# A change to a kernel

A Trainium2 kernel in Tile for eight cores. Each change is traced through the code before it is run; then its result is given, and at the end why.

## The inputs

From the reference program:

~~~python
kernel_name = 'mk_adj_resnorm_d1_adj_r2_c1aaba'
~~~

The reference program's inputs, by name, type and shape, before any split over the cores:

~~~text
x: bfloat16 [32, 256, 64]
adj: bfloat16 [32, 256, 256]
L0_gnn_W_pre: bfloat16 [128, 64]
L0_gnn_b_pre: bfloat16 [64]
L0_gnn_W_post: bfloat16 [832, 64]
L0_gnn_b_post: bfloat16 [64]
~~~

## The kernel

This version passes the check below. Lines that stand in the diff are not repeated here, as marked.

~~~python
# ... lines 1 to 8 stand in the diff
BF = mybir.dt.bfloat16
F32 = mybir.dt.float32
I16 = mybir.dt.int16
# ... lines 12 to 20 stand in the diff
CS = 2.0 ** -8 * (1 - 2.0 ** -7)
C0 = 32768.0 + 9.0
BIG = 1.0e9
AVG = 4.86
EPS = 1e-5
def input_shard_spec():
    return {
        "x": (("core_a", "core_b", "hbm"), None, None),
        "adj": (("core_a", "core_b", "hbm"), None, None),
    }
def kernel(tc, ins, outs):
    nc = tc.nc
    x, adj = ins["x"], ins["adj"]
# ... lines 34 to 50 stand in the diff
        for j in range(128):
            sel[g2 * 64 + j % 64, g2, j] = 1.0 if j < 64 else -1.0
    selt = nc.inline_tensor(sel.reshape(128, 256), name="sel")
# ... lines 54 to 367 stand in the diff
~~~

## The check

Each version is built for the chip and then run in the instruction-level simulator with its race detector on. The run must end, and the outputs must be finite and agree with the reference within bounds. A version can fail by a data race, a semaphore race, a deadlock, NaN or inf, wrong values, a read of memory that it has not written, or a refusal by the build. The simulator fills memory that was never written with NaN and refuses most reads of bytes that still belong to an earlier tile. Tile gives a tile its slot at its first write; tiles of one tag take their slots in the order in which the code first writes them, while other ready work may be reordered; a deadlock over slots is found when the kernel is built. The race detector takes semaphore waits and drains, with what follows from them, as order. Queue order serves between TensorE's matmuls and transposes, except in the row-tile case below; on another engine it does not order a compute instruction's write after an earlier compute instruction's read, whatever the distance. It also counts as data races, when nothing orders them, two engines on one PSUM bank and 32-partition quadrant, reads included; two matmuls from different row tiles of one tiling mode into one bank and quadrant; and two Pool instructions in which different Q7 cores both read or both write the same 16 partitions, the cores being counted from each operand's start partition. A wait on an engine's compute instruction covers its earlier compute instructions. Most reads of SBUF or PSUM bytes last written under another tensor's name are refused, padding included.

## Change 1, to the kernel above

~~~diff
--- before.py
+++ after.py
@@ -1,8 +1,6 @@
 import numpy as np
 import ml_dtypes
-import concourse.tile as tile
 from concourse import mybir
-from concourse.kernels.custom_comms.mesh import tile_mesh_allgather_device
 ALU = mybir.AluOpType
 ACT = mybir.ActivationFunctionType
 AX = mybir.AxisListType
@@ -12,9 +10,9 @@
 U16 = mybir.dt.uint16
 U32 = mybir.dt.uint32
 G, N, D = 4, 256, 64
-BS, NQ, QP = 13, 5, 6
-VP = 4 * BS * QP
-RP = 66
+BS, NQ, NJ = 13, 5, 4
+NB = NQ * NJ
+SW = 80
 KEXP = 19
 F0 = 25
 LEAD = 1.0625
@@ -34,17 +32,15 @@
     wpre, bpre = ins["L0_gnn_W_pre"], ins["L0_gnn_b_pre"]
     wpost, bpost = ins["L0_gnn_W_post"], ins["L0_gnn_b_post"]
     out = outs[0]
-    cb = np.zeros((128, 128 + 128 + VP + 128), np.float32)
+    NR = BS * NB
+    cb = np.zeros((128, 128 + 128 + NR + 128), np.float32)
     cb[:, 0:128] = np.eye(128)
     cb[:, 128:256] = -np.eye(128)
-    cb[:, 256:256 + VP] = np.tile(np.repeat(np.arange(BS - 1, -1, -1), QP), 4)[None, :]
+    cb[:, 256:256 + NR] = np.repeat(np.arange(BS - 1, -1, -1), NB)[None, :]
     ic = np.eye(64) - 1.0 / 64
-    cb[0:64, 256 + VP:256 + VP + 64] = ic
-    cb[64:128, 256 + VP + 64:256 + VP + 128] = ic
-    mk = np.zeros((128, NQ), np.float32)
-    for p in range(128):
-        mk[p, (p % 64) % NQ] = 1.0
-    mkt = nc.inline_tensor(mk, name="mk")
+    for h in range(2):
+        cb[64 * h:64 * h + 64, 256 + NR:320 + NR] = ic
+        cb[64 * h:64 * h + 64, 320 + NR:] = np.eye(64)
     cbt = nc.inline_tensor(cb.astype(ml_dtypes.bfloat16), name="cb")
     sel = np.zeros((128, 2, 128), np.float32)
     for g2 in range(2):
@@ -54,314 +50,365 @@
     with (
         tc.tile_pool(name="sb", bufs=1) as sb,
         tc.tile_pool(name="wk", bufs=2) as wk,
-        tc.psum_pool(name="ps", bufs=4) as psp,
+        tc.psum_pool(name="ps", bufs=2) as psp,
+        tc.psum_pool(name="gp", bufs=1) as gpp,
         tc.psum_pool(name="sp", bufs=2) as spp,
     ):
         def ps(shape, dtype=F32):
             return psp.tile(shape, dtype, name="ps", tag="ps", uniquify=True)
+        gp = nc.gpsimd
         xs = sb.tile([128, 2, G, D], BF, name="xs")
-        for t in range(2):
-            (nc.sync if t == 0 else nc.scalar).dma_start(out=xs[:, t], in_=x[:, :, :].rearrange("g (p t) c -> t p g c", t=2)[t])
+        xv = x[:, :, :].rearrange("g (t p) c -> t p g c", t=2)
+        nc.sync.dma_start(out=xs[:, 0], in_=xv[0])
+        nc.scalar.dma_start(out=xs[:, 1], in_=xv[1])
         cs = sb.tile([128, cb.shape[1]], BF, name="cs")
-        nc.scalar.dma_start(out=cs[:], in_=cbt[:, :])
-        bd1 = sb.tile([128, 128], BF, name="bd1")
-        bd2 = sb.tile([128, 128], BF, name="bd2")
-        nc.vector.memset(bd2[:], 0.0)
-        nc.vector.memset(bd1[:], 0.0)
-        for h in range(2):
-            r = slice(64 * h, 64 * h + 64)
-            nc.gpsimd.dma_start(out=bd2[r, r], in_=wpre[64:128, :])
+        nc.scalar.dma_start(out=cs[:, 0:128], in_=cbt[:, 0:128])
+        wp2 = sb.tile([128, 2, D], BF, name="wp2")
+        nc.sync.dma_start(out=wp2[:, 0], in_=wpre[:, :])
+        nc.sync.dma_start(out=wp2[0:64, 1], in_=wpre[64:128, :])
+        w1p_ = [wp2[0:64, 0], wp2[64:128, 1]]
+        w2p_ = [wp2[0:64, 1], wp2[64:128, 0]]
+        nc.scalar.dma_start(out=wp2[64:128, 1], in_=wpre[0:64, :])
         As = sb.tile([128, G, 2, N], BF, name="As")
         for g in range(G):
             eng = nc.sync if g % 2 == 0 else nc.scalar
-            eng.dma_start(out=As[:, g], in_=adj[g, :, :].rearrange("(p t) m -> p t m", t=2))
-        for h in range(2):
-            r = slice(64 * h, 64 * h + 64)
-            nc.gpsimd.dma_start(out=bd1[r, r], in_=wpre[0:64, :])
+            eng.dma_start(out=As[:, g], in_=adj[g, :, :].rearrange("(t p) m -> p t m", t=2))
+        nc.sync.dma_start(out=cs[:, 128:], in_=cbt[:, 128:])
+        wview = wpost[64:832, :].rearrange("(s p) c -> p s c", s=3)
+        w3 = sb.tile([64, 3, 3, D], BF, name="w3")
+        for st in range(3):
+            nc.sync.dma_start(out=w3[:, st], in_=wview[64 * st:64 * st + 64])
         wa = sb.tile([128, 3, D], BF, name="wa")
-        nc.sync.dma_start(out=wa[:], in_=wpost[64:832, :].rearrange("(s p) c -> p s c", s=3)[64:192])
+        nc.sync.dma_start(out=wa[:], in_=wview[64:192])
         wb = sb.tile([128, 3, D], BF, name="wb")
-        wview = wpost[64:832, :].rearrange("(s p) c -> p s c", s=3)
         nc.sync.dma_start(out=wb[0:64], in_=wview[0:64])
         nc.sync.dma_start(out=wb[64:128], in_=wview[192:256])
-        w3 = sb.tile([64, 3, 3, D], BF, name="w3")
-        for st in range(3):
-            nc.gpsimd.dma_start(out=w3[:, st], in_=wview[64 * st:64 * st + 64])
         wx = sb.tile([64, D], BF, name="wx")
-        nc.gpsimd.dma_start(out=wx[:], in_=wpost[0:64, :])
-        w1 = sb.tile([64, D], BF, name="w1")
-        nc.gpsimd.dma_start(out=w1[:], in_=wpre[0:64, :])
-        bpc = sb.tile([64, 1], BF, name="bpc")
-        nc.gpsimd.dma_start(out=bpc[:], in_=bpre[:].rearrange("(d o) -> d o", o=1))
-        bpr = sb.tile([128, 128], BF, name="bpr")
+        nc.sync.dma_start(out=wx[:], in_=wpost[0:64, :])
+        bpr = sb.tile([128, D], BF, name="bpr")
+        bpo = sb.tile([1, D], BF, name="bpo")
         nc.vector.memset(bpr[:], 0.0)
         for h in range(2):
-            nc.gpsimd.dma_start(out=bpr[0:1, 64 * h:64 * h + 64], in_=bpre[:].rearrange("(o d) -> o d", o=1))
-        bpo = sb.tile([1, D], BF, name="bpo")
-        nc.gpsimd.dma_start(out=bpo[:], in_=bpost[:].rearrange("(o d) -> o d", o=1))
+            nc.sync.dma_start(out=bpr[64 * h:64 * h + 1, :], in_=bpre[:].rearrange("(o d) -> o d", o=1))
+        nc.sync.dma_start(out=bpo[:], in_=bpost[:].rearrange("(o d) -> o d", o=1))
+        bpc = sb.tile([64, 1], BF, name="bpc")
+        nc.sync.dma_start(out=bpc[:], in_=bpre[:].rearrange("(d o) -> d o", o=1))
         sels = sb.tile([128, 2, 128], F32, name="sels")
-        nc.gpsimd.dma_start(out=sels[:], in_=selt[:, :].rearrange("p (a b) -> p a b", a=2))
+        nc.sync.dma_start(out=sels[:], in_=selt[:, :].rearrange("p (a b) -> p a b", a=2))
         ident = cs[:, 0:128]
         nident = cs[:, 128:256]
-        rconst = cs[:, 256:256 + VP]
-        icp = [cs[:, 256 + VP + 64 * h:256 + VP + 64 * h + 64] for h in range(2)]
+        rconst = cs[:, 256:256 + NR]
+        epsc = sb.tile([128, 1], F32, name="epsc")
+        nc.vector.memset(epsc[:], EPS)
+        warm = sb.tile([128, 1], F32, name="warm")
+        nc.scalar.activation(out=warm[:], in_=epsc[:], func=ACT.Ln, bias=1.0)
+        A1 = sb.tile([128, G, 2, NJ, 2, SW], BF, name="A1")
+        W = sb.tile([128, 2, 2, NJ, 2, SW], BF, name="W")
+        V5 = sb.tile([128, 2, NJ, 66], BF, name="V5")
+        V6 = sb.tile([128, 2, BS, NJ, NQ], BF, name="V6")
+        VS = sb.tile([128, 2, G, 130], BF, name="VS")
+        xT = sb.tile([128, 2, N], BF, name="xT")
+        nc.vector.memset(A1[:].rearrange("p g t j c w -> p (g t j c) w")[:, :, 64:].bitcast(U32), 0)
+        gp.memset(W[:].rearrange("p a d j c w -> p (a d j c) w")[:, :, 64:].bitcast(U32), 0)
+        nc.vector.memset(V6[:].rearrange("p a i j q -> p a (i j q)")[:, :, (BS - 1) * NB:], 0.0)
+        nc.vector.memset(V5[:, :, :, 64:], 0.0)
         ones = sb.tile([128, 128], BF, name="ones")
         nc.vector.memset(ones[:], 1.0)
         sgn = sb.tile([128, 1], F32, name="sgn")
         nc.vector.memset(sgn[0:64], -BIG)
         nc.vector.memset(sgn[64:128], BIG)
-        epsc = sb.tile([128, 1], F32, name="epsc")
-        nc.vector.memset(epsc[:], EPS)
-        W = sb.tile([128, 2, 2, 2, 4, RP], BF, name="W")
-        mks = sb.tile([128, NQ], F32, name="mks")
-        nc.gpsimd.dma_start(out=mks[:], in_=mkt[:, :])
-        VS = sb.tile([128, 2, G, 130], BF, name="VS")
-        nc.gpsimd.memset(VS[:, :, :, 128:130], 1.0)
-        V5 = sb.tile([128, 2, 4, RP], BF, name="V5")
-        nc.gpsimd.memset(V5[:, :, :, 64:], 0.0)
-        V6 = sb.tile([128, 2, 4, BS, QP], BF, name="V6")
-        nc.gpsimd.memset(V6[:].rearrange("k a r i q -> k (a r i q)").bitcast(U32), 0)
-        xT = sb.tile([128, 2, N], BF, name="xT")
+        gp.memset(VS[:, :, :, 128:130], 1.0)
+        bd2 = sb.tile([128, 128], BF, name="bd2")
+        gp.memset(bd2[:], 0.0)
         pt = ps([128, 2, 2, 128], BF)
-        for pr in range(2):
-            for t in range(2):
+        for t in range(2):
+            for pr in range(2):
                 nc.tensor.transpose(pt[:, pr, t, :], xs[:, t, 2 * pr:2 * pr + 2, :], ident)
-        nc.vector.tensor_copy(out=xT[:].rearrange("k r (p t) -> k r t p", t=2), in_=pt[:])
-        vps = [ps([128, 4, 64]) for _ in range(2)]
+        nc.vector.tensor_copy(out=xT[:].bitcast(U32), in_=pt[:].rearrange("k r t p -> k r (t p)").bitcast(U32))
+        vps = ps([128, 2, NJ, 64])
+        for g2 in range(2):
+            r = slice(64 * g2, 64 * g2 + 64)
+            for pr in range(2):
+                nc.tensor.matmul(vps[r, pr].rearrange("k j m -> k (j m)"), lhsT=w2p_[g2], rhs=xT[r, pr, :], start=True, stop=True)
+        v4 = vps[:, :, :, 0:60].rearrange("k a j (i q) -> k a i j q", q=NQ)
+        nc.vector.tensor_copy(out=V6[:, 0, 0:BS - 1], in_=v4[:, 0])
+        nc.scalar.activation(out=V6[:, 1, 0:BS - 1], in_=v4[:, 1], func=ACT.Copy)
+        nc.vector.tensor_copy(out=V6[:, :, BS - 1, :, 0:4], in_=vps[:, :, :, 60:64])
+        rk = gpp.tile([128, 2, 512], F32, name="rk", tag="gp")
+        for pr in range(2):
+            nc.tensor.matmul(rk[:, pr, 0:NR], lhsT=ident, rhs=rconst, start=True, stop=False)
+        V8 = V6[:].rearrange("k a i j q -> k a (i j q)")
+        for s in range(1, BS):
+            w_ = (BS - s) * NB
+            e = wk.tile([128, 2, w_], BF, name="cmp%d" % s, tag="cmp", bufs=6)
+            nc.vector.tensor_tensor(out=e[:], in0=V8[:, :, s * NB:], in1=V8[:, :, 0:w_], op=ALU.is_ge)
+            for pr in range(2):
+                nc.tensor.matmul(rk[:, pr, s * NB:NR], lhsT=ident, rhs=e[:, pr], start=False, stop=False)
+                nc.tensor.matmul(rk[:, pr, 0:w_], lhsT=nident, rhs=e[:, pr], start=False, stop=(s == BS - 1))
         mab = sb.tile([128, 2], F32, name="mab")
-        for pr in range(2):
-            nc.tensor.matmul(vps[pr][:].rearrange("k r j -> k (r j)"), lhsT=bd2[:], rhs=xT[:, pr, :], start=True, stop=True)
-            nc.vector.tensor_reduce(out=mab[:, pr:pr + 1], in_=vps[pr][:], axis=AX.XY, op=ALU.max, apply_absolute_value=True)
+        nc.vector.tensor_reduce(out=mab[:], in_=vps[:], axis=AX.XY, op=ALU.max, apply_absolute_value=True)
         nc.vector.tensor_scalar(out=mab[:], in0=mab[:], scalar1=1e-30, scalar2=LEAD / CS, op0=ALU.max, op1=ALU.mult)
         rsc = sb.tile([128, 2], F32, name="rsc")
         nc.vector.reciprocal(out=rsc[:], in_=mab[:])
-        nc.vector.tensor_scalar(out=V5[:, 0, :, 0:64], in0=vps[0][:], scalar1=rsc[:, 0:1], scalar2=None, op0=ALU.mult)
-        nc.scalar.activation(out=V5[:, 1, :, 0:64], in_=vps[1][:], func=ACT.Copy, scale=rsc[:, 1:2])
-        for pr in range(2):
-            nc.vector.tensor_copy(out=V6[:, pr, :, :, 0:NQ], in_=V5[:, pr, :, 0:BS * NQ].rearrange("k r (i q) -> k r i q", q=NQ))
-        rk = [ps([128, 4, BS * QP]) for _ in range(2)]
-        for pr in range(2):
-            nc.tensor.matmul(rk[pr][:].rearrange("k r f -> k (r f)"), lhsT=ident, rhs=rconst, start=True, stop=False)
-        V8 = V6[:].rearrange("k a r i q -> k (a r) (i q)")
-        for s in range(1, BS):
-            w_ = (BS - s) * QP
-            e = wk.tile([128, 8, w_], BF, name="cmp%d" % s, tag="cmp", bufs=4)
-            nc.vector.tensor_tensor(out=e[:], in0=V8[:, :, s * QP:], in1=V8[:, :, 0:w_], op=ALU.is_ge)
-            for pr in range(2):
-                eo = e[:, 4 * pr:4 * pr + 4, :]
-                nc.tensor.matmul(rk[pr][:, :, s * QP:], lhsT=ident, rhs=eo, start=False, stop=False)
-                nc.tensor.matmul(rk[pr][:, :, 0:w_], lhsT=nident, rhs=eo, start=False, stop=(s == BS - 1))
+        for pr in range(2):
+            nc.scalar.activation(out=V5[:, pr, :, 0:64], in_=vps[:, pr], func=ACT.Copy, scale=rsc[:, pr:pr + 1])
+        AM = sb.tile([128, G * NQ, N], BF, name="AM")
+        def build_a1(g, eng):
+            src = As[:, g].rearrange("p t (j w) -> p (t j) w", j=NJ).unsqueeze(2).to_broadcast([128, 2 * NJ, 2, 64])
+            eng.tensor_scalar(out=A1[:, g].rearrange("p t j c w -> p (t j) c w")[:, :, :, 0:64], in0=src,
+                              scalar1=0.0, scalar2=LEAD, op0=ALU.is_gt, op1=ALU.mult)
+        def am_tile(u0, u1, eng):
+            am = spp.tile([128, u1 - u0, 2, 128], BF, name="am", tag="S")
+            for u in range(u0, u1):
+                g, kt = divmod(u, NQ)
+                for t in range(2):
+                    src = A1[:, g, t].rearrange("p j c w -> p (j c w)").rearrange("p (k q) -> p q k", q=NQ)[:, kt]
+                    nc.tensor.transpose(am[:, u - u0, t, :], src, ident)
+            for a in range(u0, u1, 4):
+                b = min(a + 4, u1)
+                src, dst = am[:, a - u0:b - u0].rearrange("k u t p -> k (u t p)"), AM[:, a:b].rearrange("k u n -> k (u n)")
+                if (a // 4) % 2 == eng:
+                    nc.vector.tensor_copy(out=dst.bitcast(U32), in_=src.bitcast(U32))
+                else:
+                    nc.scalar.activation(out=dst, in_=src, func=ACT.Copy)
+        for g in range(G):
+            build_a1(g, nc.vector)
+        am_tile(0, 8, 1)
+        am_tile(8, 16, 1)
+        am_tile(16, 20, 1)
         step = float(KEXP * 128)
         top = float((F0 + KEXP * (BS - 1)) * 128)
         bot = float(F0 * 128)
-        Wm = sb.tile([128, 2, NQ, 4, 2, 128], BF, name="Wm")
-        for pr in range(2):
-            rin = rk[pr][:].rearrange("k r (i q) -> k r i q", q=QP)[:, :, :, 0:NQ]
-            def nat(a):
-                return a[:, :, 0:BS * NQ].rearrange("k r (i q) -> k r i q", q=NQ)
-            pm = wk.tile([128, 2, 4, RP], BF, name="pm", tag="pm")
-            nc.gpsimd.memset(pm[:, :, :, 64:], 0.0)
-            nc.vector.tensor_scalar(out=nat(pm[:, 0].bitcast(I16)), in0=rin, scalar1=step, scalar2=bot, op0=ALU.mult, op1=ALU.add)
-            nc.vector.tensor_scalar(out=nat(pm[:, 1].bitcast(I16)), in0=rin, scalar1=-step, scalar2=top - 32768.0, op0=ALU.mult, op1=ALU.add)
-            nc.scalar.activation(out=nat(W[:, pr, 0, 0].bitcast(I16)), in_=rin, func=ACT.Copy, scale=step, bias=bot + 8)
-            nc.scalar.activation(out=nat(W[:, pr, 1, 0].bitcast(I16)), in_=rin, func=ACT.Copy, scale=-step, bias=top + 8)
+        wt = sb.tile([128, 2, NQ, 2, 2, D], BF, name="wt")
+        for pr in range(2):
+            rin = rk[:, pr, 0:NR].rearrange("k (i j q) -> k j i q", i=BS, j=NJ)
+            def body(a):
+                return a[:, :, 0:BS * NQ].rearrange("k j (i q) -> k j i q", q=NQ)
+            nc.scalar.activation(out=body(W[:, pr, 0, :, 0].bitcast(I16)), in_=rin, func=ACT.Copy, scale=step, bias=bot + 8)
+            nc.vector.tensor_scalar(out=body(W[:, pr, 1, :, 0].bitcast(I16)), in0=rin, scalar1=-step, scalar2=top + 8, op0=ALU.mult, op1=ALU.add)
             for d in range(2):
-                nc.vector.tensor_tensor(out=W[:, pr, d, 1], in0=pm[:, d], in1=V5[:, pr], op=ALU.mult)
-            wp = ps([128, 4, 2, 2, 64], BF)
-            for c in range(2):
-                for d in range(2):
-                    for r in range(4):
-                        nc.tensor.transpose(wp[64 * c:64 * c + 64, r, :, d, :], W[:, pr, d, c, r, 0:64], ident)
-            wt = wk.tile([128, 4 * 2 * 128], BF, name="wt", tag="wt")
-            nc.vector.tensor_copy(out=wt[:].bitcast(U32), in_=wp[:].rearrange("k r g d c -> k (r g d c)").bitcast(U32))
-            for q in range(NQ):
-                nc.vector.tensor_scalar(out=Wm[:, pr, q].rearrange("k r g c -> k (r g c)"), in0=wt[:], scalar1=mks[:, q:q + 1], scalar2=None, op0=ALU.mult)
+                nc.vector.scalar_tensor_tensor(
+                    out=W[:, pr, d, :, 1, 0:65], in0=W[:, pr, d, :, 0, 0:65], scalar=(1 - 2 * d) / LEAD, in1=V5[:, pr, :, 0:65],
+                    op0=ALU.mult, op1=ALU.mult)
+            for k0, k1 in ((0, 2), (2, 5)):
+                wps = ps([128, k1 - k0, 2, 2, D], BF)
+                for kt in range(k0, k1):
+                    for d in range(2):
+                        src = W[:, pr, d].rearrange("p j c w -> p (j c w)").rearrange("p (k q) -> p q k", q=NQ)[:, kt]
+                        nc.tensor.transpose(wps[:, kt - k0, :, d, :], src, ident)
+                if k0 == 0:
+                    nc.vector.tensor_copy(out=wt[:, pr, k0:k1].rearrange("k q g d c -> k (q g d c)").bitcast(U32),
+                                          in_=wps[:].rearrange("k q g d c -> k (q g d c)").bitcast(U32))
+                else:
+                    nc.scalar.activation(out=wt[:, pr, k0:k1], in_=wps[:], func=ACT.Copy)
         AT = sb.tile([128, G, 2, N], BF, name="AT")
-        AM = sb.tile([128, G, 4, N], BF, name="AM")
-        A1 = sb.tile([128, G, 2, N], BF, name="A1")
-        for g in range(G):
-            nc.vector.tensor_scalar(out=A1[:, g], in0=As[:, g], scalar1=0.0, scalar2=LEAD, op0=ALU.is_gt, op1=ALU.mult)
-            am = ps([128, 4, 2, 128], BF)
-            for r in range(4):
-                for t in range(2):
-                    for c in range(2):
-                        nc.tensor.transpose(am[64 * c:64 * c + 64, r, t, :], A1[:, g, t, 64 * r:64 * r + 64], ident)
-            if g % 2:
-                nc.vector.tensor_copy(out=AM[:, g].rearrange("k r n -> k (r n)").bitcast(U32), in_=am[:].rearrange("k r t p -> k (r t p)").bitcast(U32))
-            else:
-                nc.scalar.activation(out=AM[:, g], in_=am[:].rearrange("k r t p -> k r (t p)"), func=ACT.Copy)
-        for g in range(G):
-            ap = ps([128, 2, 2, 128], BF)
-            for kt in range(2):
-                for t in range(2):
-                    nc.tensor.transpose(ap[:, kt, t, :], As[:, g, t, kt * 128:kt * 128 + 128], ident)
-            nc.scalar.activation(out=AT[:, g], in_=ap[:].rearrange("k a t p -> k a (t p)"), func=ACT.Copy)
         vn = ps([128, 2, 2, 128])
+        for h in range(2):
+            r = slice(64 * h, 64 * h + 64)
+            gp.tensor_copy(out=bd2[r, r], in_=w2p_[h])
         for kt in range(2):
             for pr in range(2):
                 nc.tensor.matmul(vn[:, kt, pr, :], lhsT=xT[:, pr, kt * 128:kt * 128 + 128], rhs=bd2[:], start=True, stop=True)
         vnv = vn[:].rearrange("m k r (g d) -> m k (r g) d", g=2)
         nc.scalar.activation(out=VS[:, :, :, 0:64], in_=vnv, func=ACT.Copy)
         nc.scalar.activation(out=VS[:, :, :, 64:128], in_=vnv, func=ACT.Square)
-        up = ps([128, 2, 2, 128])
-        for pr in range(2):
-            for t in range(2):
-                nc.tensor.matmul(up[:, pr, t, :], lhsT=ones[:], rhs=bpr[:], start=True, stop=False)
-                nc.tensor.matmul(up[:, pr, t, :], lhsT=xT[:, pr, 0:N].rearrange("k (p t) -> k t p", t=2)[:, t], rhs=bd1[:], start=False, stop=True)
-        U = sb.tile([128, G, 2, D], F32, name="U")
-        nc.scalar.activation(
-            out=U[:].rearrange("p (r g) t d -> p r t g d", g=2),
-            in_=up[:].rearrange("p r t (g d) -> p r t g d", g=2), func=ACT.Copy)
-        dg = sb.tile([128, G, 2], F32, name="dg")
-        rdg = sb.tile([128, G, 2], F32, name="rdg")
-        PQ = sb.tile([128, G, 2, 128], F32, name="PQ")
         for g in range(G):
-            st = ps([128, 2, 129])
-            for t in range(2):
-                for kt in range(2):
-                    nc.tensor.matmul(st[:, t, :], lhsT=AT[:, g, kt, t * 128:t * 128 + 128], rhs=VS[:, kt, g, 0:129], start=(kt == 0), stop=(kt == 1))
-            nc.vector.tensor_copy(out=dg[:, g, :], in_=st[:, :, 128])
-            nc.vector.tensor_scalar(out=rdg[:, g, :], in0=dg[:, g, :], scalar1=1.0, scalar2=None, op0=ALU.max)
-            nc.vector.reciprocal(out=rdg[:, g, :], in_=rdg[:, g, :])
-            nc.vector.tensor_tensor(out=PQ[:, g], in0=st[:, :, 0:128], in1=rdg[:, g, :].unsqueeze(2).to_broadcast([128, 2, 128]), op=ALU.mult)
-        ld = sb.tile([128, G, 2], F32, name="ld")
-        amp = sb.tile([128, G, 2], F32, name="amp")
-        att = sb.tile([128, G, 2], F32, name="att")
+            ap = ps([128, 2, 2, 128], BF)
+            for kt in range(2):
+                for t in range(2):
+                    nc.tensor.transpose(ap[:, kt, t, :], As[:, g, t, kt * 128:kt * 128 + 128], ident)
+            nc.vector.tensor_copy(out=AT[:, g].rearrange("k a n -> k (a n)").bitcast(U32), in_=ap[:].rearrange("k a t p -> k (a t p)").bitcast(U32))
+        def x4(pr, g2, t):
+            return xT[64 * g2:64 * g2 + 64, pr, :].rearrange("k (p t) -> k t p", t=4)[:, t]
+        UU = sb.tile([128, 2, 4, 128], BF, name="UU")
+        for pr in range(2):
+            up = ps([128, 4, D])
+            for t in range(4):
+                for g2 in range(2):
+                    r = slice(64 * g2, 64 * g2 + 64)
+                    nc.tensor.matmul(up[r, t, :], lhsT=ones[r, 0:64], rhs=bpr[r, :], start=True, stop=False)
+                    nc.tensor.matmul(up[r, t, :], lhsT=x4(pr, g2, t), rhs=w1p_[g2], start=False, stop=True)
+            nc.vector.tensor_copy(out=UU[:, pr, :, 0:64], in_=up[:])
+        gp.tensor_tensor(out=UU[:, :, :, 64:128], in0=UU[:, :, :, 0:64], in1=UU[:, :, :, 0:64], op=ALU.mult)
+        gp.tensor_scalar(out=UU[:, :, :, 64:128], in0=UU[:, :, :, 64:128], scalar1=-1.0, scalar2=None, op0=ALU.mult)
+        dg = sb.tile([128, 2, 4], F32, name="dg")
+        rdg = sb.tile([128, 2, 4], F32, name="rdg")
+        ne = sb.tile([128, 2, 4], F32, name="ne")
+        PQ = sb.tile([128, 2, 4, 128], F32, name="PQ")
+        dia = sb.tile([128, 2, 4, 64], BF, name="dia")
+        def at4(pr, g2, t, kt):
+            return AT[:, 2 * pr + g2, kt, :].rearrange("k (p t) -> k t p", t=4)[:, t]
+        dgp = ps([128, 2, 4])
+        for pr in range(2):
+            for t in range(4):
+                for g2 in range(2):
+                    for kt in range(2):
+                        nc.tensor.matmul(dgp[64 * g2:64 * g2 + 64, pr, t:t + 1], lhsT=at4(pr, g2, t, kt), rhs=ones[:, 0:1], start=(kt == 0), stop=(kt == 1))
+        nc.vector.tensor_copy(out=dg[:], in_=dgp[:])
+        nc.vector.tensor_scalar(out=rdg[:], in0=dg[:], scalar1=1.0, scalar2=None, op0=ALU.max)
+        nc.vector.reciprocal(out=rdg[:], in_=rdg[:])
+        nc.vector.tensor_scalar(out=ne[:], in0=dg[:], scalar1=-1.0, scalar2=0.0, op0=ALU.add, op1=ALU.min)
+        for pr in range(2):
+            for t in range(4):
+                gp.tensor_scalar(out=dia[:, pr, t], in0=cs[:, 320 + NR:], scalar1=ne[:, pr, t:t + 1], scalar2=None, op0=ALU.mult)
+        for pr in range(2):
+            st = ps([128, 4, 128])
+            for t in range(4):
+                for g2 in range(2):
+                    r = slice(64 * g2, 64 * g2 + 64)
+                    for kt in range(2):
+                        nc.tensor.matmul(st[r, t, :], lhsT=at4(pr, g2, t, kt), rhs=VS[:, kt, 2 * pr + g2, 0:128], start=(kt == 0), stop=False)
+                    nc.tensor.matmul(st[r, t, :], lhsT=dia[r, pr, t], rhs=UU[r, pr, t], start=False, stop=True)
+            nc.vector.tensor_tensor(out=PQ[:, pr], in0=st[:], in1=rdg[:, pr].unsqueeze(2).to_broadcast([128, 4, 128]), op=ALU.mult)
+        ld = sb.tile([128, 2, 4], F32, name="ld")
+        amp = sb.tile([128, 2, 4], F32, name="amp")
+        att = sb.tile([128, 2, 4], F32, name="att")
         nc.scalar.activation(out=ld[:], in_=dg[:], func=ACT.Ln, bias=1.0)
         nc.vector.tensor_scalar(out=amp[:], in0=ld[:], scalar1=1.0 / AVG, scalar2=None, op0=ALU.mult)
         nc.vector.tensor_scalar(out=att[:], in0=ld[:], scalar1=EPS, scalar2=1.0 / AVG, op0=ALU.max, op1=ALU.mult)
         nc.vector.reciprocal(out=att[:], in_=att[:])
-        rw = sb.tile([128, G, 2], F32, name="rw")
-        nc.vector.tensor_tensor(out=rw[:], in0=dg[:], in1=rdg[:], op=ALU.mult)
-        nc.vector.tensor_scalar(out=rw[:], in0=rw[:], scalar1=-1.0, scalar2=None, op0=ALU.add)
-        MS = sb.tile([128, G, 2, 128], BF, name="MS")
-        MST = sb.tile([128, G, 2, 128], BF, name="MST")
-        P, Q = PQ[:, :, :, 0:64], PQ[:, :, :, 64:128]
-        t1 = sb.tile([128, G, 2, D], F32, name="t1")
-        t2 = sb.tile([128, G, 2, D], F32, name="t2")
-        t3 = sb.tile([128, G, 2, D], F32, name="t3")
-        gp = nc.gpsimd
-        gp.tensor_tensor(out=t1[:], in0=U[:], in1=rw[:].unsqueeze(3).to_broadcast([128, G, 2, D]), op=ALU.mult)
-        gp.tensor_tensor(out=t2[:], in0=P, in1=t1[:], op=ALU.add)
-        gp.tensor_copy(out=MS[:, :, :, 0:64], in_=t2[:])
-        gp.tensor_tensor(out=t2[:], in0=t2[:], in1=P, op=ALU.add)
-        gp.tensor_tensor(out=t2[:], in0=t2[:], in1=U[:], op=ALU.add)
-        gp.tensor_tensor(out=t2[:], in0=t2[:], in1=t1[:], op=ALU.mult)
-        gp.tensor_tensor(out=t3[:], in0=P, in1=P, op=ALU.mult)
-        gp.tensor_tensor(out=t2[:], in0=t2[:], in1=t3[:], op=ALU.add)
-        gp.tensor_tensor(out=t3[:], in0=Q, in1=t2[:], op=ALU.subtract)
-        nc.vector.tensor_scalar(out=t3[:], in0=t3[:], scalar1=0.0, scalar2=None, op0=ALU.max)
-        nc.scalar.activation(out=MS[:, :, :, 64:128], in_=t3[:], func=ACT.Sqrt, bias=epsc[:])
-        mp = ps([128, G, 2, 128], BF)
-        for g in range(G):
-            for t in range(2):
-                nc.tensor.transpose(mp[:, g, t, :], MS[:, g, t, :], ident)
-        nc.scalar.activation(out=MST[:], in_=mp[:], func=ACT.Copy)
         def center(t, shape, name):
-            P_, F_ = shape[0], shape[1:-1]
-            sm = sb.tile([P_, int(np.prod(F_))], F32, name=name + "m")
+            P_, F_ = shape
+            sm = sb.tile([P_, F_], F32, name=name + "m")
             nc.vector.tensor_reduce(out=sm[:], in_=t, axis=AX.X, op=ALU.add)
-            nc.vector.tensor_scalar(out=sm[:], in0=sm[:], scalar1=1.0 / 64, scalar2=None, op0=ALU.mult)
-            o = sb.tile([P_, int(np.prod(F_)), D], BF, name=name + "c")
-            nc.vector.tensor_tensor(out=o[:], in0=t, in1=sm[:].unsqueeze(2).to_broadcast([P_, int(np.prod(F_)), D]), op=ALU.subtract)
+            o = sb.tile([P_, F_, D], F32, name=name + "f")
+            nc.vector.scalar_tensor_tensor(out=o[:], in0=sm[:].unsqueeze(2).to_broadcast([P_, F_, D]), scalar=-1.0 / 64, in1=t, op0=ALU.mult, op1=ALU.add)
             return o
-        wac = center(wa[:], [128, 3, D], "wa")
-        wbc = center(wb[:], [128, 3, D], "wb")
         wsum = sb.tile([64, 3, D], F32, name="wsum")
         gp.tensor_tensor(out=wsum[:], in0=w3[:, 0], in1=w3[:, 1], op=ALU.add)
         gp.tensor_tensor(out=wsum[:], in0=wsum[:], in1=w3[:, 2], op=ALU.add)
-        wsc = center(wsum[:], [64, 3, D], "wsum")
-        wxc = center(wx[:].unsqueeze(1), [64, 1, D], "wx")
-        boc = center(bpo[:].unsqueeze(1), [1, 1, D], "bpo")
-        w1p = ps([64, 2, 64], BF)
+        MS = sb.tile([128, 2, 4, 128], BF, name="MS")
+        MST = sb.tile([128, 2, 4, 128], BF, name="MST")
+        P, Q = PQ[:, :, :, 0:64], PQ[:, :, :, 64:128]
+        sq = sb.tile([128, 2, 4, D], F32, name="sq")
+        vr0 = sb.tile([128, 2, 4, D], F32, name="vr0")
+        for pr in range(2):
+            gp.tensor_tensor(out=sq[:, pr], in0=P[:, pr], in1=P[:, pr], op=ALU.mult)
+            gp.tensor_tensor(out=vr0[:, pr], in0=Q[:, pr], in1=sq[:, pr], op=ALU.subtract)
+            gp.tensor_copy(out=MS[:, pr, :, 0:64], in_=P[:, pr])
+            nc.vector.tensor_scalar(out=vr0[:, pr], in0=vr0[:, pr], scalar1=0.0, scalar2=None, op0=ALU.max)
+        wac = center(wa[:], [128, 3], "wa")
+        wbcf = center(wb[:], [128, 3], "wb")
+        wscf = center(wsum[:], [64, 3], "wsum")
+        wxcf = center(wx[:].unsqueeze(1), [64, 1], "wx")
+        bocf = center(bpo[:].unsqueeze(1), [1, 1], "bpo")
+        wbc = sb.tile([128, 192], BF, name="wbc")
+        gp.tensor_copy(out=wbc[:], in_=wbcf[:].rearrange("k s c -> k (s c)"))
+        wsc = sb.tile([64, 192], BF, name="wsc")
+        gp.tensor_copy(out=wsc[:], in_=wscf[:].rearrange("k s c -> k (s c)"))
+        wxc = sb.tile([64, D], BF, name="wxc")
+        gp.tensor_copy(out=wxc[:], in_=wxcf[:, 0])
+        boc = sb.tile([1, D], BF, name="boc")
+        gp.tensor_copy(out=boc[:], in_=bocf[:, 0])
+        w1t = ps([64, 2, 64], BF)
         for h in range(2):
-            nc.tensor.transpose(w1p[:, h, :], w1[:], ident[0:64, 0:64])
+            nc.tensor.transpose(w1t[:, h, :], w1p_[0], ident[0:64, 0:64])
         w1T = sb.tile([64, 128], BF, name="w1T")
-        nc.vector.tensor_copy(out=w1T[:], in_=w1p[:].rearrange("k h d -> k (h d)"))
+        nc.vector.tensor_copy(out=w1T[:], in_=w1t[:].rearrange("k h d -> k (h d)"))
+        id2 = sb.tile([64, 2, 64], BF, name="id2")
+        gp.tensor_copy(out=id2[:], in_=ident[0:64, 0:64].unsqueeze(1).to_broadcast([64, 2, 64]))
         wcp = ps([128, 192])
-        id2 = sb.tile([64, 2, 64], BF, name="id2")
-        nc.vector.tensor_copy(out=id2[:], in_=ident[0:64, 0:64].unsqueeze(1).to_broadcast([64, 2, 64]))
-        nc.tensor.matmul(wcp[:], lhsT=w1T[:], rhs=wsc[:].rearrange("k s c -> k (s c)"), start=True, stop=False)
-        nc.tensor.matmul(wcp[:, 0:64], lhsT=id2[:].rearrange("k a b -> k (a b)"), rhs=wxc[:, 0, :], start=False, stop=True)
-        wc = sb.tile([128, 2, 192], BF, name="wc")
-        nc.vector.memset(wc[:], 0.0)
-        for h in range(2):
-            r = slice(64 * h, 64 * h + 64)
-            nc.vector.tensor_copy(out=wc[r, h, :], in_=wcp[r, :])
+        nc.tensor.matmul(wcp[:], lhsT=w1T[:], rhs=wsc[:], start=True, stop=False)
+        nc.tensor.matmul(wcp[:, 0:64], lhsT=id2[:].rearrange("k a b -> k (a b)"), rhs=wxc[:], start=False, stop=True)
+        wc = sb.tile([128, 192], BF, name="wc")
+        nc.vector.tensor_copy(out=wc[:], in_=wcp[:])
         bp_ = ps([1, 192])
-        nc.tensor.matmul(bp_[:], lhsT=bpc[:], rhs=wsc[:].rearrange("k s c -> k (s c)"), start=True, stop=False)
-        nc.tensor.matmul(bp_[:, 0:64], lhsT=ones[0:1, 0:1], rhs=boc[:, 0, :], start=False, stop=True)
-        brow = sb.tile([128, 192], BF, name="brow")
-        nc.vector.memset(brow[:], 0.0)
-        nc.vector.tensor_copy(out=brow[0:1, :], in_=bp_[:])
+        nc.tensor.matmul(bp_[:], lhsT=bpc[:], rhs=wsc[:], start=True, stop=False)
+        nc.tensor.matmul(bp_[:, 0:64], lhsT=ones[0:1, 0:1], rhs=boc[:], start=False, stop=True)
+        brow = sb.tile([128, 2, 192], BF, name="brow")
+        gp.memset(brow[:], 0.0)
+        nc.vector.tensor_copy(out=brow[0:1], in_=bp_[:].unsqueeze(1).to_broadcast([1, 2, 192]))
         dsp = ps([128, 2, 2])
         for h in range(2):
             nc.tensor.matmul(dsp[:, h, :], lhsT=sels[:, h, :], rhs=mab[:], start=True, stop=True)
         dsc = sb.tile([128, 2, 2], F32, name="dsc")
         nc.vector.tensor_scalar(out=dsc[:], in0=dsp[:], scalar1=2.0 ** -23 / LEAD, scalar2=None, op0=ALU.mult)
-        MX = sb.tile([128, G, N], BF, name="MX")
-        O = sb.tile([128, G, 2, D], BF, name="O")
-        for pr in range(2):
-            acc = None
-            for ch in range(2 * NQ):
-                q, h = ch // 2, ch % 2
-                S = spp.tile([128, 2, 2, N], F32, name="S", tag="S")
-                for r2 in range(2):
-                    r = 2 * h + r2
+        wag = sb.tile([128, G, 192], BF, name="wag")
+        wae = sb.tile([128, 192], BF, name="wae")
+        waf = wac[:].rearrange("k s c -> k (s c)")
+        for g in range(G):
+            gp.tensor_scalar(out=wag[:, g], in0=waf, scalar1=dsc[:, g % 2, g // 2:g // 2 + 1], scalar2=None, op0=ALU.mult)
+        gp.tensor_scalar(out=wae[:], in0=waf, scalar1=sgn[:], scalar2=None, op0=ALU.mult)
+        O = [sb.tile([128, 4 * D], BF, name="O%d" % pr) for pr in range(2)]
+        every = [sb.tile([128, 8, 4 * D], BF, name="ev%d" % pr) for pr in range(2)]
+        with tc.collective(replica_groups=[list(range(8))], shared_outs=[e[:] for e in every], sems=2) as cc:
+            for pr in range(2):
+                acc = None
+                for ch in range(2 * NQ):
+                    kt, jh = ch // 2, ch % 2
+                    S = spp.tile([128, 2, 2, N], F32, name="S", tag="S")
                     for g2 in range(2):
-                        nc.tensor.matmul(S[:, r2, g2, :], lhsT=Wm[:, pr, q, r, g2, :], rhs=AM[:, 2 * pr + g2, r, :], start=True, stop=True)
-                low = S[:].rearrange("p r g n -> p (r g n)").bitcast(U16).rearrange("p (f two) -> p f two", two=2)[:, :, 0]
-                na = wk.tile([128, 4 * N], U16, name="acc", tag="acc", bufs=6)
-                if ch in (4, 8):
-                    nc.vector.tensor_tensor(out=na[:], in0=low, in1=acc[:], op=ALU.max)
-                    acc = na
-                else:
-                    nc.scalar.activation(out=na[:], in_=low, func=ACT.Copy)
-                    if acc is None:
+                        for jj in range(2):
+                            j = 2 * jh + jj
+                            r = slice(32 * j, 32 * j + 32)
+                            nc.tensor.matmul(S[:, jj, g2, :], lhsT=wt[r, pr, kt, g2].rearrange("k d c -> k (d c)"),
+                                             rhs=AM[r, (2 * pr + g2) * NQ + kt, :], start=True, stop=True,
+                                             tile_position=(32 * j, 0))
+                    low = S[:].rearrange("p r g n -> p (r g n)").bitcast(U16).rearrange("p (f two) -> p f two", two=2)[:, :, 0]
+                    na = wk.tile([128, 4 * N], U16, name="acc", tag="acc", bufs=6)
+                    if ch in (4, 8):
+                        nc.vector.tensor_tensor(out=na[:], in0=low, in1=acc[:], op=ALU.max)
                         acc = na
                     else:
-                        nb = wk.tile([128, 4 * N], U16, name="acc", tag="acc", bufs=6)
-                        nc.vector.tensor_tensor(out=nb[:], in0=na[:], in1=acc[:], op=ALU.max)
-                        acc = nb
-            M = wk.tile([128, 2, N], U16, name="M", tag="M")
-            nc.vector.tensor_tensor(out=M[:].rearrange("p g n -> p (g n)"), in0=acc[:, 0:2 * N], in1=acc[:, 2 * N:], op=ALU.max)
-            em = wk.tile([128, 2, N], BF, name="em", tag="em")
-            nc.vector.tensor_scalar(out=em[:], in0=M[:], scalar1=0.0, scalar2=sgn[:], op0=ALU.is_equal, op1=ALU.mult)
-            dm = wk.tile([128, 2, N], BF, name="dm", tag="dm")
-            for g2 in range(2):
-                nc.vector.tensor_scalar(out=dm[:, g2], in0=M[:, g2], scalar1=-C0, scalar2=dsc[:, g2, pr:pr + 1], op0=ALU.add, op1=ALU.mult)
-            nc.vector.tensor_tensor(out=MX[:, 2 * pr:2 * pr + 2], in0=dm[:], in1=em[:], op=ALU.add)
-            gs = slice(2 * pr, 2 * pr + 2)
-            Y = wk.tile([128, 2, 2, D], F32, name="Y", tag="Y")
-            Y2 = wk.tile([128, 2, 2, D], F32, name="Y2", tag="Y2")
-            for g2 in range(2):
-                g = 2 * pr + g2
-                Gp = ps([128, 2, 3, D])
-                for t in range(2):
-                    go = Gp[:, t].rearrange("p s c -> p (s c)")
-                    nc.tensor.matmul(go, lhsT=ones[:], rhs=brow[:], start=True, stop=False)
-                    xl = xT[:, pr, 0:N].rearrange("k (p t) -> k t p", t=2)[:, t]
-                    nc.tensor.matmul(go, lhsT=xl, rhs=wc[:, g2, :], start=False, stop=False)
-                    nc.tensor.matmul(go[:, 0:64], lhsT=xl, rhs=icp[g2], start=False, stop=False)
-                    nc.tensor.matmul(go, lhsT=MST[:, g, t, :], rhs=wbc[:].rearrange("k s c -> k (s c)"), start=False, stop=False)
-                    nc.tensor.matmul(go, lhsT=MX[:, g, t * 128:t * 128 + 128], rhs=wac[:].rearrange("k s c -> k (s c)"), start=False, stop=True)
-                bc = lambda a: a.unsqueeze(2).to_broadcast([128, 2, D])
-                nc.vector.tensor_tensor(out=Y[:, g2], in0=Gp[:, :, 1, :], in1=bc(amp[:, g, :]), op=ALU.mult)
-                nc.vector.tensor_tensor(out=Y2[:, g2], in0=Gp[:, :, 2, :], in1=bc(att[:, g, :]), op=ALU.mult)
-                nc.vector.tensor_tensor(out=Y[:, g2], in0=Gp[:, :, 0, :], in1=Y[:, g2], op=ALU.add)
-            nc.vector.tensor_tensor(out=Y[:], in0=Y[:], in1=Y2[:], op=ALU.add)
-            nc.scalar.activation(out=Y2[:], in_=Y[:], func=ACT.Square)
-            vr = wk.tile([128, 4], F32, name="vr", tag="vr")
-            nc.vector.tensor_reduce(out=vr[:], in_=Y2[:].rearrange("p g t c -> p (g t) c"), axis=AX.X, op=ALU.add)
-            sd = wk.tile([128, 4], F32, name="sd", tag="sd")
-            nc.scalar.activation(out=sd[:], in_=vr[:], func=ACT.Sqrt, bias=epsc[:], scale=1.0 / 64)
-            nc.vector.reciprocal(out=sd[:], in_=sd[:])
-            nc.vector.tensor_tensor(
-                out=O[:, gs].rearrange("p g t c -> p (g t) c"), in0=Y[:].rearrange("p g t c -> p (g t) c"),
-                in1=sd[:].unsqueeze(2).to_broadcast([128, 4, D]), op=ALU.mult)
-        every = sb.tile([128, 8, G * 2 * D], BF, name="every")
-        tile_mesh_allgather_device(tc, every[:], O[:].rearrange("p g t c -> p (g t c)"), "R p f -> S p R f", replica_groups=[list(range(8))])
-        for r in range(8):
-            eng = nc.sync if r % 2 == 0 else nc.scalar
-            eng.dma_start(out=out[G * r:G * r + G, :, :].rearrange("g (p t) c -> p g t c", t=2),
-                          in_=every[:, r, :].rearrange("p (g t c) -> p g t c", g=G, t=2))
+                        nc.scalar.activation(out=na[:], in_=low, func=ACT.Copy)
+                        if acc is None:
+                            acc = na
+                        else:
+                            nb = wk.tile([128, 4 * N], U16, name="acc", tag="acc", bufs=6)
+                            nc.vector.tensor_tensor(out=nb[:], in0=na[:], in1=acc[:], op=ALU.max)
+                            acc = nb
+                M = wk.tile([128, 2 * N], U16, name="M", tag="M")
+                nc.vector.tensor_tensor(out=M[:], in0=acc[:, 0:2 * N], in1=acc[:, 2 * N:], op=ALU.max)
+                dm = wk.tile([128, 2 * N], BF, name="dm", tag="dm")
+                nc.vector.tensor_scalar(out=dm[:], in0=M[:], scalar1=-C0, scalar2=None, op0=ALU.add)
+                em = wk.tile([128, 2 * N], BF, name="em", tag="em")
+                nc.vector.tensor_scalar(out=em[:], in0=M[:], scalar1=0.0, scalar2=None, op0=ALU.is_equal)
+                nc.scalar.activation(out=MS[:, pr, :, 64:128], in_=vr0[:, pr], func=ACT.Sqrt, bias=epsc[:])
+                mp = ps([128, 4, 128], BF)
+                for t in range(4):
+                    nc.tensor.transpose(mp[:, t, :], MS[:, pr, t, :], ident)
+                nc.scalar.activation(out=MST[:, pr], in_=mp[:], func=ACT.Copy)
+                Gp = gpp.tile([128, 2, 512], F32, name="Gp", tag="gp")
+                def go(t, part=slice(0, 128)):
+                    return Gp[part, t // 2, (t % 2) * 192:(t % 2) * 192 + 192]
+                for h in range(2):
+                    nc.tensor.matmul(Gp[:, h, 0:384], lhsT=ones[:], rhs=brow[:].rearrange("k t c -> k (t c)"), start=True, stop=False)
+                for t in range(4):
+                    nc.tensor.matmul(go(t), lhsT=MST[:, pr, t, :], rhs=wbc[:], start=False, stop=False)
+                for t in range(4):
+                    for g2 in range(2):
+                        r = slice(64 * g2, 64 * g2 + 64)
+                        nc.tensor.matmul(go(t, r), lhsT=x4(pr, g2, t), rhs=wc[r, :], start=False, stop=False)
+                        nc.tensor.matmul(go(t, r)[:, 0:64], lhsT=x4(pr, g2, t), rhs=cs[r, 256 + NR:320 + NR], start=False, stop=False)
+                d4 = dm[:].rearrange("k (g p t) -> k g t p", g=2, t=4)
+                for t in range(4):
+                    for g2 in range(2):
+                        r = slice(64 * g2, 64 * g2 + 64)
+                        nc.tensor.matmul(go(t, r), lhsT=d4[:, g2, t], rhs=wag[:, 2 * pr + g2], start=False, stop=False)
+                e4 = em[:].rearrange("k (f t) -> k t f", t=4)
+                for t in range(4):
+                    nc.tensor.matmul(go(t), lhsT=e4[:, t], rhs=wae[:], start=False, stop=(t % 2 == 1))
+                Gv = Gp[:, :, 0:384].rearrange("p h (t s c) -> p h t s c", t=2, s=3)
+                Y = wk.tile([128, 2, 2, D], F32, name="Y", tag="Y")
+                Y2 = wk.tile([128, 2, 2, D], F32, name="Y2", tag="Y2")
+                def bc(a):
+                    return a[:, pr].rearrange("p (h t) -> p h t", h=2).unsqueeze(3).to_broadcast([128, 2, 2, D])
+                nc.vector.tensor_tensor(out=Y[:], in0=Gv[:, :, :, 1, :], in1=bc(amp), op=ALU.mult)
+                nc.vector.tensor_tensor(out=Y2[:], in0=Gv[:, :, :, 2, :], in1=bc(att), op=ALU.mult)
+                nc.vector.tensor_tensor(out=Y[:], in0=Gv[:, :, :, 0, :], in1=Y[:], op=ALU.add)
+                nc.vector.tensor_tensor(out=Y[:], in0=Y[:], in1=Y2[:], op=ALU.add)
+                nc.scalar.activation(out=Y2[:], in_=Y[:], func=ACT.Square)
+                vr = wk.tile([128, 4], F32, name="vr", tag="vr")
+                nc.vector.tensor_reduce(out=vr[:], in_=Y2[:].rearrange("p h t c -> p (h t) c"), axis=AX.X, op=ALU.add)
+                sd = wk.tile([128, 4], F32, name="sd", tag="sd")
+                nc.scalar.activation(out=sd[:], in_=vr[:], func=ACT.Sqrt, bias=epsc[:], scale=1.0 / 64)
+                nc.vector.reciprocal(out=sd[:], in_=sd[:])
+                nc.vector.tensor_tensor(
+                    out=O[pr][:].rearrange("p (t c) -> p t c", c=D), in0=Y[:].rearrange("p h t c -> p (h t) c"),
+                    in1=sd[:].unsqueeze(2).to_broadcast([128, 4, D]), op=ALU.mult)
+                cc.remote_dma_broadcast_einops(every[pr][:], O[pr][:], remote_sem=cc.sems[pr], repeat="R p f -> S p R f")
+                cc.wait_inc(cc.sems[pr], 16, acquire=[every[pr][:]])
+                ov = out[:, :, :].rearrange("(r a g) (p t) c -> a (g p) r (t c)", a=2, g=2, t=4)[pr]
+                for h in range(2):
+                    eng = nc.sync if h == 0 else nc.scalar
+                    eng.dma_start(out=ov[:, 4 * h:4 * h + 4], in_=every[pr][:, 4 * h:4 * h + 4])
~~~

### Trace

1. The hunks, in order.
- Imports: the allgather helper goes. Constants: `NJ=4`, `NB=20`, `SW=80`; `QP`, `VP`, `RP` go.
- Constants table `cb`: width 384+NR with NR=260, ending in a centring block and an `eye(64)` per half.
- Pools: `ps` has 2 buffers, new `gp` has 1, `sp` keeps 2.
- Loads: nodes split as `(t p)`; weights and biases move from the Pool queue to `nc.sync`/`nc.scalar`; `wp2` replaces `bd1` and `w1`.
- New `A1`, `W`, `V6`, `AM`, `wt` layouts; ranking in one `rk` tile.
- Statistics with rows ordered (graph half, p), node 4p+t; `UU` and `dia` serve degree 0.
- Main loop: 32-row matmuls with `tile_position=(32 * j, 0)`; `Gp` in two banks.
- Exchange: `tc.collective` with one semaphore per `pr`.

2. PSUM space. Largest `ps` tiles are `vps` and `st`, 512 fp32 = 2 KiB, so 2 banks. `rk`/`Gp` are [2,512] fp32, 2 banks. `S` is 1024 fp32 and `am` is 8·2·128 bf16, each 4 KiB, times 2 slots: 4 banks. The total is exactly 8. SBUF growth (A1 and AM 10240 B each, W 5120 B) is small.

3. Could two slots of `ps` deadlock? The order is `pt`, `vps`, four `wps`, `vn`, four `ap`, two `up`, `dgp`, two `st`, `w1t`, `wcp`, `bp_`, `dsp`, two `mp`. The second `wps` needs `vps` freed. Its readers are the `V6` copies, the `mab` reduce and the `V5` activations, all needing only `vps` itself. `bp_` needs `w1t` freed by the `w1T` copy. `rk` is freed by the `rin` reads before `Gp` is written. No cycle appears.

4. Can the loads cast on a hardware queue? The Trainium skill's DMA page restricts casts to the Pool queue. `xs`, `As`, `wa` and `wb` are bf16 tiles already filled by sync or scalar, so x, adj and wpost are bf16. wpre, bpre and bpost formerly came by Pool only. Sharing wpost's dtype is the natural reading, and a small residual risk.

5. Indices of `W`. The view `(j c w)` has 640 elements, read as 5k+kt. Since 160/5 = 32 and 80/5 = 16, k = 32j+16c+i, with w = 5i+q and q = kt. Row tile j=0 takes k 0..31, j=3 takes 96..127. `A1` uses the same view with both c copies equal, so each row of `wt` meets the right neighbour.

6. Is padding defined? `body` writes columns 0..64; the memset covers 64..79 first; c=1 writes 0..64 from `V5`, whose column 64 is memset. `A1[..., 64:]` is zero. The `V6` slot i=12, q=4 comes from the memset of elements 240..259. The largest pattern is 253·128+8 = 32392, a finite bf16, so zero products stay zero. No unwritten byte is read.

7. Ranking. At s=1, w_=240: `V8[20:]` against `V8[0:240]`; at s=12, w_=20. `rconst` repeats 12..0 twenty times. Ranks come from bf16(v), values from bf16(v·rsc). Since rsc>0 and rounding is monotone, a tie can choose a value about one bf16 step off, no more. `W1 = W0·(±1/LEAD)·V5` equals the old `pm·V5`.

8. Row tiles. For ch=0, j=0 goes to bank 0 of the slot and j=1 to bank 1; `S[:, jj]` fixes the bank. For ch=1, j=2 and 3 use the other slot. At ch=2 the slot returns after its release by the reader. Thus no bank holds two unordered row tiles. In `vps`, `up`, the `dia` matmul of `st`, and the 64-row matmuls of `Gp`, row half r writes output half r, hence different quadrants.

9. Accumulation bits. In `st`, each (t,g2) runs kt=0, kt=1, `dia` before the next start, so a later start cannot break an open group. In `Gp`, each bank has one start, the `brow` matmul over 0:384; everything else adds. `wcp` starts over 192 columns, then adds to 64. `rk` starts each pr in its own bank. The PSUM page's rule is kept.

10. bf16 transposes. `wps[:, kt-k0, :, d, :]` has two runs of 64 elements; `am` and `mp` have runs of 128. All runs are even and aligned, so the word-pair warning does not bite.

11. Degree 0. `ne`=-1 gives P=-U and Q=U²; the former formula gave mean -U, variance 0. The rounded square leaves a small variance error, but the 1e9 terms through `wae` dominate such rows. For degree ≥1, `ne`=0. `dm` now stays unscaled, with `dsc` folded into `wag`: the same relative precision. `dsc[:, g % 2, g // 2]` matches [g2, pr].

12. Output mapping. `d4` takes n=4p+t, `e4` yields column g·64+p, `MST` columns carry the same order. For `out`, the g stride 256·64=16384 equals 64·256, so `(g p)` merges. `O` is [128, (t c)]. Order agrees.

13. Pool cores. `gp.memset(bd2[:], 0.0)` writes partitions 64..127 with cores 4..7, then `gp.tensor_copy(out=bd2[r, r], ...)` at h=1 starts at 64 and uses cores 0..3. Is there a wait? Both write one tile and Pool order alone would not serve. Tile tracks WAW per tile and generates the semaphores, so the overlap is a recorded dependency needing a Pool wait. That wait also covers the earlier `W` and `VS` memsets. PE reads `bd2` behind a wait on the last copy. The other Pool operands start at partition 0. The clash closes if the recorded dependency becomes a wait, which Tile's charge of all semaphores supports.

14. Engine legality. Pool operands (`UU`, `PQ`, `vr0`, `wac`, `cs`) lie in SBUF. Each vector instruction has at most one PSUM tensor: `Gv` pairs with `Y`, `low` with `acc`. Two-SBUF-input instructions start in one quadrant.

15. Exchange. Each `pr` has its own destination `every[pr]`, source `O[pr]` and `cc.sems[pr]`, so one round's increments cannot satisfy the other's wait. `cc.wait_inc(cc.sems[pr], 16, acquire=[every[pr][:]])` precedes both output reads. The Trainium skill does not say how much each sender of this broadcast adds; eight senders at 2 each would give 16. Neither buffer is reused, so no late arrival overwrites live data.

16. Weighing. No certain fault was found. The riskiest new access is the h=1 Pool copy into `bd2`, closed by the tracked overlap with its memset. Lesser doubts are the broadcast's increment and the dtype of wpre and the biases. The forecast is a pass, with a Pool data race as the likeliest alternative.

Verdict before the run: it passes the check (chance of passing: 69 in 100).

### Result

The version passed the check.

## Why change 1 passed

A near version deadlocked:

~~~text
concourse.bass_interp.DeadlockException: Deadlock detected!
Tile wbc_526 (needed by I-527, InstTensorCopy from kernel.py::294) is waiting for a slot of tag 'wbc' (without tag= or offset=, a tile's tag is its name) of pool 'sb' (bufs=1); all of that tag's slots are held by wbc_512.
Tile wxc_530 (needed by I-531, InstTensorCopy from kernel.py::298) is waiting for a slot of tag 'wxc' (without tag= or offset=, a tile's tag is its name) of pool 'sb' (bufs=1); all of that tag's slots are held by wxc_520.
Tile Gp_819 (needed by I-820, InstMatmult from kernel.py::373) is waiting for a slot of tag 'gp' of pool 'gp' (bufs=1); all of that tag's slots are held by Gp_668.
[cut]
~~~

From that version to this one (the hunks that bear on the fault; 8 others are left out):

~~~diff
--- before.py
+++ after.py
@@ -270,5 +272,5 @@
             sm = sb.tile([P_, F_], F32, name=name + "m")
             nc.vector.tensor_reduce(out=sm[:], in_=t, axis=AX.X, op=ALU.add)
-            o = sb.tile([P_, F_, D], F32, name=name + "c")
+            o = sb.tile([P_, F_, D], F32, name=name + "f")
             nc.vector.scalar_tensor_tensor(out=o[:], in0=sm[:].unsqueeze(2).to_broadcast([P_, F_, D]), scalar=-1.0 / 64, in1=t, op0=ALU.mult, op1=ALU.add)
             return o
~~~

The place most easily broken is `center`, which names its result `name + "f"`. The call `wbcf = center(wb[:], [128, 3], "wb")` therefore makes a tile of tag `wbf`, while the bf16 copy that follows is `wbc = sb.tile([128, 192], BF, name="wbc")`. Two tags mean two slots, so `gp.tensor_copy(out=wbc[:], in_=wbcf[...])` can write while it reads its source.

The near version had `name=name + "c"`. Its result for "wb" was also named `wbc`, in pool `sb` with `bufs=1`. The message states the deciding rule: without tag= or offset=, a tile's tag is its name. `wbc_526`, needed by I-527, an InstTensorCopy, waits for the slot held by `wbc_512`, which is likely the centred tile that this copy reads. The source cannot be released before its reader runs, and the reader cannot run without the slot. `wxc_530` and `wxc_520` repeat this for "wx".

`Gp_819` waiting on `Gp_668` is likely a consequence: the first `Gp` group needs `wbc`, so it never finishes.

In the kernel before the change, `center` also used `name + "c"`, but `wbc` there was only a Python variable bound to that tile; no second tile bore the name.

On a chip. No chip run of this version is shown, and a pass in the simulator leaves that open.

The trace in hindsight. The forecast was right, but no step decided it: step 3 asks about slots only for `ps` and `gp`, and the tag names in `sb` were never compared.

Step 2, "SBUF growth (A1 and AM 10240 B each, W 5120 B)": those are whole sizes. Growth is 6144, 2048 and 896 B, and `Wm`, 20480 B, is gone. "Largest `ps` tiles are `vps` and `st`" omits `vn`, also 512 fp32.

Step 3, "all needing only `vps` itself": the `V5` activations also need `rsc`, which derives from `vps`; no cycle follows.

Step 4 guessed the bias and wpre dtypes; the build's acceptance settles it. Step 13 rested on Tile's wait, and no race was reported. Its remark that the other Pool operands start at partition 0 clears nothing: one that spans 128 partitions puts cores 4..7 on partitions 64..127, where the h=1 copy uses cores 0..3, and the step shows no Pool wait for those that follow the copy. Step 15's 16 is confirmed: eight pushes of 2.

To carry over. When a helper builds tile names from a prefix and new tiles are added beside it in a `bufs=1` pool, compare every resulting name: a copy whose source and destination share one tag with a single slot waits for its own source's slot.
